# Ordering the two phases of the spatial-attention sums on the PE engine in a graph-attention kernel

A Trainium2 kernel in raw Bass, reviewed for correctness before it was run.

## The reference

~~~python
import numpy as np
import jax
import jax.numpy as jnp
def _softmax(x, axis=-1):
    return jax.nn.softmax(x, axis=axis)
def _gelu(x):
    return jax.nn.gelu(x, approximate=True)
def _silu(x):
    return jax.nn.silu(x)
def _sigmoid(x):
    return jax.nn.sigmoid(x)
def _layernorm(x, axis=-1, eps=1e-5):
    m = jnp.mean(x, axis=axis, keepdims=True)
    v = jnp.var(x, axis=axis, keepdims=True)
    return (x - m) / jnp.sqrt(v + eps)
def _scatter_add(tgt, idx, src, axis=0):
    return tgt.at[idx].add(src)
def _segment_sum(src, seg, n):
    return jax.ops.segment_sum(src, seg, n)
kernel_name = 'mk_conv_seq_d1_conv_nchw256_f40d03'
def setup_inputs(seed: int = 0):
    np.random.seed(seed)
    _w = jnp.asarray
    def _rec_inputs():
        import jax
        import jax.numpy as jnp
        _gk = jax.random.key(seed)
        x = 7.22e-05 + 1 * jax.random.normal(jax.random.fold_in(_gk, 1), (16, 256, 64, 32), jnp.float32)
        return x
    x = _rec_inputs()
    def _L0_conv_setup():
        import jax, jax.numpy as jnp
        import numpy as np
        B, C, H, W = (16, 256, 64, 32)
        HID = C // 8
        NEG = -9000000000000000.0
        def _spatial_adj(h, w):
            ii, jj = np.meshgrid(np.arange(h), np.arange(w), indexing='ij')
            pi, pj = (ii.reshape(-1), jj.reshape(-1))
            di = np.abs(pi[:, None] - pi[None, :])
            dj = np.abs(pj[:, None] - pj[None, :])
            return (di <= 1) & (dj <= 1) & ~((di == 0) & (dj == 0))
        def _channel_adj(c):
            i = np.arange(c)
            return np.abs(i[:, None] - i[None, :]) == 1
        def _bn_relu(y, g, b, m, v):
            inv = g / jnp.sqrt(v + 1e-05)
            return jax.nn.relu(y * inv[:, None, None] + (b - m * inv)[:, None, None])
        key = jax.random.key(seed)
        ks = jax.random.split(key, 12)
        return {'x': jax.random.normal(ks[0], (B, C, H, W), dtype=jnp.float32), 'wa': jax.random.normal(ks[1], (HID, C), dtype=jnp.float32) * 0.05, 'ga': jax.random.uniform(ks[2], (HID,), dtype=jnp.float32) + 0.5, 'ba': jax.random.normal(ks[3], (HID,), dtype=jnp.float32) * 0.1, 'ma': jnp.zeros((HID,), dtype=jnp.float32), 'va': jnp.ones((HID,), dtype=jnp.float32), 'ws': jax.random.normal(ks[4], (HID, C), dtype=jnp.float32) * 0.05, 'gs': jax.random.uniform(ks[5], (HID,), dtype=jnp.float32) + 0.5, 'bs': jax.random.normal(ks[6], (HID,), dtype=jnp.float32) * 0.1, 'ms': jnp.zeros((HID,), dtype=jnp.float32), 'vs': jnp.ones((HID,), dtype=jnp.float32), 'gama': jax.random.uniform(ks[7], (1,), dtype=jnp.float32)}
    _L0_conv_all = _L0_conv_setup()
    _L0_conv_in = {k: v for k, v in _L0_conv_all.items() if k in ('wa', 'ga', 'ba', 'ma', 'va', 'ws', 'gs', 'bs', 'ms', 'vs', 'gama', )}
    del _L0_conv_all
    return {
        "x": x,
        "L0_conv_wa": _L0_conv_in["wa"],
        "L0_conv_ga": _L0_conv_in["ga"],
        "L0_conv_ba": _L0_conv_in["ba"],
        "L0_conv_ma": _L0_conv_in["ma"],
        "L0_conv_va": _L0_conv_in["va"],
        "L0_conv_ws": _L0_conv_in["ws"],
        "L0_conv_gs": _L0_conv_in["gs"],
        "L0_conv_bs": _L0_conv_in["bs"],
        "L0_conv_ms": _L0_conv_in["ms"],
        "L0_conv_vs": _L0_conv_in["vs"],
        "L0_conv_gama": _L0_conv_in["gama"],
    }
def reference(x, L0_conv_wa, L0_conv_ga, L0_conv_ba, L0_conv_ma, L0_conv_va, L0_conv_ws, L0_conv_gs, L0_conv_bs, L0_conv_ms, L0_conv_vs, L0_conv_gama):
    import jax
    import jax.numpy as jnp
    def _L0_conv_ref(x, wa, ga, ba, ma, va, ws, gs, bs, ms, vs, gama):
        import jax, jax.numpy as jnp
        import numpy as np
        B, C, H, W = (16, 256, 64, 32)
        HID = C // 8
        NEG = -9000000000000000.0
        def _spatial_adj(h, w):
            ii, jj = np.meshgrid(np.arange(h), np.arange(w), indexing='ij')
            pi, pj = (ii.reshape(-1), jj.reshape(-1))
            di = np.abs(pi[:, None] - pi[None, :])
            dj = np.abs(pj[:, None] - pj[None, :])
            return (di <= 1) & (dj <= 1) & ~((di == 0) & (dj == 0))
        def _channel_adj(c):
            i = np.arange(c)
            return np.abs(i[:, None] - i[None, :]) == 1
        def _bn_relu(y, g, b, m, v):
            inv = g / jnp.sqrt(v + 1e-05)
            return jax.nn.relu(y * inv[:, None, None] + (b - m * inv)[:, None, None])
        b, c, h, w = x.shape
        n = h * w
        adj = jnp.asarray(_spatial_adj(h, w))
        cadj = jnp.asarray(_channel_adj(c))
        alpha = _bn_relu(jnp.einsum('bchw,oc->bohw', x, wa), ga, ba, ma, va)
        sigma = _bn_relu(jnp.einsum('bchw,oc->bohw', x, ws), gs, bs, ms, vs)
        xf = x.reshape(b, c, n)
        af = alpha.reshape(b, -1, n)
        sf = sigma.reshape(b, -1, n)
        att = jnp.einsum('bkn,bkm->bnm', af, sf)
        att = jax.nn.softmax(jnp.where(adj, att, NEG), axis=2)
        h_s = jnp.einsum('bnm,bcm->bcn', att, xf).reshape(b, c, h, w)
        Gc = jnp.einsum('bcn,bdn->bcd', xf, xf)
        catt = jax.nn.softmax(jnp.where(cadj, Gc, NEG), axis=2)
        h_p = jnp.einsum('bcd,bdn->bcn', catt, xf).reshape(b, c, h, w)
        h_prime = jax.nn.elu(h_s + h_p)
        return (1.0 - gama) * x + gama * h_prime
    def _gn(v, G=32, eps=1e-5):
        B_, C_, H_, W_ = v.shape
        g = v.reshape(B_, G, C_ // G, H_, W_)
        m = jnp.mean(g, axis=(2, 3, 4), keepdims=True)
        s = jnp.var(g, axis=(2, 3, 4), keepdims=True)
        return ((g - m) / jnp.sqrt(s + eps)).reshape(v.shape)
    def _ln_c(v, eps=1e-6):
        m = jnp.mean(v, axis=1, keepdims=True)
        s = jnp.var(v, axis=1, keepdims=True)
        return (v - m) / jnp.sqrt(s + eps)
    def _ln_t(v, eps=1e-5):
        m = jnp.mean(v, axis=-1, keepdims=True)
        s = jnp.var(v, axis=-1, keepdims=True)
        return (v - m) / jnp.sqrt(s + eps)
    def _to_tokens(v):
        B_, C_, H_, W_ = v.shape
        return v.reshape(B_, C_, H_ * W_).transpose(0, 2, 1)
    def _from_tokens(t, like):
        B_, C_, H_, W_ = like.shape
        return t.transpose(0, 2, 1).reshape(B_, C_, H_, W_)
    x = _L0_conv_ref(x, L0_conv_wa, L0_conv_ga, L0_conv_ba, L0_conv_ma, L0_conv_va, L0_conv_ws, L0_conv_gs, L0_conv_bs, L0_conv_ms, L0_conv_vs, L0_conv_gama)
    return x
_drawn_inputs = setup_inputs
def setup_inputs(seed=0):
    import zlib
    import numpy as np
    out = dict(_drawn_inputs(seed))
    spreads = {'L0_conv_ma': (0.0, 0.1),
     'L0_conv_va': (1.0, 0.6),
     'L0_conv_ms': (0.0, 0.3),
     'L0_conv_vs': (1.0, 0.594)}
    factors = {}
    for name, (base, spread) in spreads.items():
        noise = np.random.default_rng([zlib.crc32(name.encode()), seed]).standard_normal(out[name].shape)
        drawn = base * np.exp(spread * noise) if base else spread * noise
        out[name] = jnp.asarray(drawn.astype(out[name].dtype))
    for name, factor in factors.items():
        out[name] = (out[name] * factor).astype(out[name].dtype)
    return out
~~~

## The kernel before

This version failed with a data race:

~~~text
PsumBankConflict: PSUM bank conflict (core 0): PE WRITE(z01) and the earlier PE WRITE(z01) both use PSUM bank 5, partitions 0-31, and nothing orders them: the earlier instruction is PE instruction #202 and engine PE is only synchronized with PE instructions through #181. PSUM collision: two Tensor Engine matmuls from different row tiles (stationary operands at SBUF partitions 64 and 0, tiling mode 64x128) write the same PSUM bank quadrant (partitions 0-127 and 0-127) without ordering. The PE array runs different row tiles of one tiling mode concurrently; on trn2 this is NRT error 1004 (PSUM_COLLISION) at 4 or more fp32 columns per matmul and silently wrong sums at 1-2 columns. Order the two with a semaphore wait, or put them on different banks. (neuron-cc's scheduler fences such pairs, in a pass concourse does not run; Tile serializes the accesses to each PSUM bank.)
Prior Instruction I-4807 :  PE Matmult out=[dt.float32@z01_set+384:[[512, 128], [1, 128]]] in=[dt.float32@probs_t0_set+33152:[[512, 64], [1, 128]], dt.float32@upper0_set+279424:[[4352, 64], [1, 128]]] start_tensor_calc=False stop_tensor_calc=True tile_size=(64, 128) tile_position=(64, 0) 
Current Instruction I-4831 :  PE Matmult out=[dt.float32@z01_set:[[512, 128], [1, 64]]] in=[dt.float32@probs_t0_set:[[512, 64], [1, 64]], dt.float32@upper0_set+128:[[4352, 64], [1, 128]]] start_tensor_calc=False stop_tensor_calc=True tile_size=(64, 128) tile_position=(0, 0) 
~~~

~~~python
from contextlib import ExitStack
import concourse.bass as bass
from concourse import mybir
B, C, H, W = 16, 256, 64, 32
HID = C // 8
P = 128
HALF = C // P
N = H * W
QUARTERS = P // HID
QR = H // QUARTERS
QN = QR * W
WIN = 4 * W
KEYS = WIN // 2
GROUPS = N // WIN
GQ = GROUPS // QUARTERS
STEPS = B * QUARTERS
XBUFS = 3
BLENDS = 4
NEG = -9000000000000000.0
BAND = HID + 1
SHIFT = 64
EDGE, HALO = 128, 384
SPREAD = 112
NEARS = 4 * 16
C_ID, C_DOWN = 0, P
C_BAND = 2 * P
C_END = C_BAND + 3 * BAND
C_MASK = C_END + 4
MASKS = 6 * WIN
C_ALL = C_MASK + MASKS
V_GAMA, V_ONE, V_MINUS = 8, 9, 10
def graph_attention(nc, x, w_t, vectors, constants, out):
    fp32, bf16 = mybir.dt.float32, mybir.dt.bfloat16
    ALU = mybir.AluOpType
    ACT = mybir.ActivationFunctionType
    AX = mybir.AxisListType
    x_img = x.rearrange("b (p h) r w -> b p h (r w)", h=HALF)
    out_img = out.rearrange("b (p h) r w -> b p h (r w)", h=HALF)
    ctx = ExitStack()
    with ctx:
        def sb(name, shape, dt=fp32):
            return ctx.enter_context(nc.sbuf_tensor(name, shape, dt))
        def bank(name):
            return ctx.enter_context(nc.psum_tensor(name, [P, 512], fp32))
        def sem(name):
            return ctx.enter_context(nc.semaphore(name))
        xs = [sb(f"x{j}", [P, HALF, N + 2 * W]) for j in range(XBUFS)]
        near = [sb(f"near{j}", [P, HALF, N]) for j in range(2)]
        upper = [sb(f"upper{j}", [P, GROUPS + 1, C]) for j in range(2)]
        const = sb("const", [P, C_ALL])
        ident_b = sb("ident_b", [P, P], bf16)
        mask_b = sb("mask_b", [P, MASKS], bf16)
        wt = sb("wt", [P, HALF, 2 * HID])
        vec = sb("vec", [P, 11])
        bn = sb("bn", [P, 8, 2])
        mix = sb("mix", [P, 2])
        query = [sb(f"query{j}", [P, QN]) for j in range(2)]
        key = [sb(f"key{j}", [P, QN + 2 * W]) for j in range(2)]
        neg_max = [sb(f"neg_max{i}", [P, GQ]) for i in range(2)]
        row_sum = [sb(f"row_sum{i}", [P, GQ]) for i in range(2)]
        row_inv = [sb(f"row_inv{i}", [P, GQ]) for i in range(2)]
        probs = [sb(f"probs{i}", [P, GQ, WIN]) for i in range(2)]
        probs_t = [sb(f"probs_t{i}", [P, GQ * P]) for i in range(2)]
        band = sb("band", [P, 3, BAND])
        gram = sb("gram", [P, 3])
        gram_e = sb("gram_e", [P, 2, 2])
        pair_max = sb("pair_max", [P, 2])
        gram_d = sb("gram_d", [P, 2, 2])
        gram_x = sb("gram_x", [P, 2, 2])
        pair_sum = sb("pair_sum", [P, 2])
        pair_inv = sb("pair_inv", [P, 2])
        catt = sb("catt", [P, 2, 2])
        elu = [sb(f"elu{i}", [P, HALF, QN]) for i in range(2)]
        blend = [sb(f"blend{i}", [P, HALF, QN]) for i in range(BLENDS)]
        xp = bank("xp")
        score = bank("score")
        et = bank("et")
        gb = bank("gb")
        z = [[bank(f"z{i}{h}") for h in range(HALF)] for i in range(2)]
        const_in = sem("const_in")
        ident_in = sem("ident_in")
        x_in = [[sem(f"x_in{j}{q}") for q in range(QUARTERS)] for j in range(XBUFS)]
        near_in = [[sem(f"near_in{j}{q}") for q in range(QUARTERS)] for j in range(2)]
        stored = [sem(f"stored{i}") for i in range(BLENDS)]
        pads_done = sem("pads_done")
        near_zero = sem("near_zero")
        casts_done = sem("casts_done")
        bn_step = sem("bn_step")
        bn_var = sem("bn_var")
        bn_root = sem("bn_root")
        bn_done = sem("bn_done")
        z_open = sem("z_open")
        xt_done = sem("xt_done")
        xt_out = sem("xt_out")
        query_done = sem("query_done")
        query_out = sem("query_out")
        key_done = sem("key_done")
        key_out = sem("key_out")
        halo_done = sem("halo_done")
        halo_out = sem("halo_out")
        score_done = sem("score_done")
        max_done = sem("max_done")
        exp_done = sem("exp_done")
        inv_done = sem("inv_done")
        norm_done = sem("norm_done")
        pt_done = sem("pt_done")
        pt_out = sem("pt_out")
        gram_done = sem("gram_done")
        gram_step = sem("gram_step")
        gram_side = sem("gram_side")
        shift_done = sem("shift_done")
        gram_ready = sem("gram_ready")
        gram_exp = sem("gram_exp")
        catt_done = sem("catt_done")
        product_done = sem("product_done")
        mix_done = sem("mix_done")
        z_done = sem("z_done")
        ez_done = sem("ez_done")
        elu_done = sem("elu_done")
        gama_done = sem("gama_done")
        keep_done = sem("keep_done")
        blend_done = sem("blend_done")
        block = ctx.enter_context(nc.Block())
        ident = const[:, C_ID:C_ID + P]
        slots = range(-QUARTERS, STEPS + 3)
        def real(s):
            return 0 <= s < STEPS
        def cols(q):
            return slice(W + q * QN, W + (q + 1) * QN)
        @block.sync
        def _(sp):
            def load_x(b, q):
                if b >= XBUFS:
                    s = (b - XBUFS) * QUARTERS + q
                    sp.wait_ge(halo_done, b - XBUFS + 1)
                    sp.wait_ge(product_done, 2 * s + 2)
                    sp.wait_ge(keep_done, s + 1)
                    sp.wait_ge(near_in[(b - XBUFS) % 2][q], NEARS * ((b - XBUFS) // 2 + 1))
                sp.dma_start(xs[b % XBUFS][:, :, cols(q)], x_img[b][:, :, q * QN:(q + 1) * QN])\
                    .then_inc(x_in[b % XBUFS][q], 16)
            def build_near(b, q):
                sp.wait_ge(x_in[b % XBUFS][q], 16 * (b // XBUFS + 1))
                if b >= 2:
                    sp.wait_ge(mix_done, 2 * ((b - 2) * QUARTERS + q) + 2)
                j, signal = b % 2, near_in[b % 2][q]
                xb = xs[b % XBUFS]
                for lo, hi in ((0, SPREAD), (SPREAD, P - 1)):
                    sp.dma_start(near[j][lo + 1:hi + 1, 0, q * QN:(q + 1) * QN], xb[lo:hi, 1, cols(q)]).then_inc(signal, 16)
                    sp.dma_start(near[j][lo:hi, 1, q * QN:(q + 1) * QN], xb[lo + 1:hi + 1, 0, cols(q)]).then_inc(signal, 16)
            def store(s):
                sp.wait_ge(blend_done, s + 1)
                q = s % QUARTERS
                sp.dma_start(out_img[s // QUARTERS, :, :, q * QN:(q + 1) * QN], blend[s % BLENDS][:, :, :])\
                    .then_inc(stored[s % BLENDS], 16)
            sp.dma_start(const[:, 0:C_BAND], constants[:, 0:C_BAND]).then_inc(ident_in, 16)
            load_x(0, 0)
            sp.dma_start(vec[:, :], vectors).then_inc(const_in, 16)
            sp.dma_start(wt[:, :, :], w_t).then_inc(const_in, 16)
            for q in range(1, QUARTERS):
                load_x(0, q)
            sp.dma_start(const[:, C_BAND:], constants[:, C_BAND:]).then_inc(const_in, 16)
            sp.wait_ge(near_zero, 2)
            for t in slots:
                b, q = t // QUARTERS, t % QUARTERS
                if b + 2 < B:
                    load_x(b + 2, q)
                if b + 1 < B:
                    build_near(b + 1, q)
                if real(t - 3):
                    store(t - 3)
            for i in range(BLENDS):
                sp.wait_ge(stored[i], 16 * (STEPS // BLENDS))
        @block.gpsimd
        def _(pool):
            def keep_x(s):
                b, q = s // QUARTERS, s % QUARTERS
                if s == 0:
                    pool.wait_ge(bn_var, 1)
                pool.wait_ge(x_in[b % XBUFS][q], 16 * (b // XBUFS + 1))
                if s >= BLENDS:
                    pool.wait_ge(stored[s % BLENDS], 16 * (s // BLENDS))
                nc.gpsimd.tensor_scalar(blend[s % BLENDS][:, :, :], xs[b % XBUFS][:, :, cols(q)], mix[:, 0:1], mix[:, 1:2],
                                        ALU.mult, ALU.add).then_inc(keep_done, 1)
            def add_elu(s):
                pool.wait_ge(keep_done, s + 1)
                pool.wait_ge(gama_done, s + 1)
                nc.gpsimd.tensor_tensor(blend[s % BLENDS][:, :, :], elu[s % 2][:, :, :], blend[s % BLENDS][:, :, :],
                                        ALU.add).then_inc(blend_done, 1)
            for j in range(XBUFS):
                nc.gpsimd.memset(xs[j][:, :, 0:W], 0.0).then_inc(pads_done, 1)
                nc.gpsimd.memset(xs[j][:, :, W + N:], 0.0).then_inc(pads_done, 1)
            for j in range(2):
                nc.gpsimd.memset(near[j][:, :, :], 0.0).then_inc(near_zero, 1)
            for t in slots:
                if real(t - 1):
                    keep_x(t - 1)
                if real(t - 3):
                    add_elu(t - 3)
        @block.scalar
        def _(act):
            def move_xt(b, q, i):
                g = GQ * q + 2 * i
                act.wait_ge(xt_done, 2 * QUARTERS * b + 2 * q + i + 1)
                if b >= 2:
                    act.wait_ge(z_done, (b - 2) * QUARTERS + q + 1)
                nc.scalar.activation(upper[b % 2][:, g:g + 2, :], xp[:, :].rearrange("p (v c) -> p v c", v=2),
                                     ACT.Copy).then_inc(xt_out, 1)
            def move_query(b):
                act.wait_ge(query_done, b + 1)
                nc.scalar.activation(query[b % 2][:, :], gb[:, :], ACT.Relu, bias=bn[:, 7, 0:1], scale=bn[:, 6, 0:1])\
                    .then_inc(query_out, 1)
            def move_key(b):
                act.wait_ge(key_done, b + 1)
                nc.scalar.activation(key[b % 2][:, W:W + QN], gb[:, :], ACT.Relu, bias=bn[:, 7, 1:2],
                                     scale=bn[:, 6, 1:2]).then_inc(key_out, 1)
            def move_halo(b):
                act.wait_ge(halo_done, b + 1)
                nc.scalar.activation(key[b % 2][:, :].rearrange("p (r w) -> p r w", w=W)[:, 0:QR + 2:QR + 1, :],
                                     gb[:, HALO:HALO + 2 * W].rearrange("p (r w) -> p r w", w=W), ACT.Relu,
                                     bias=bn[:, 7, 1:2], scale=bn[:, 6, 1:2]).then_inc(halo_out, 1)
                if b >= 2:
                    act.wait_ge(z_done, (b - 1) * QUARTERS)
                nc.scalar.activation(upper[b % 2][0:KEYS, GROUPS, :], gb[0:KEYS, EDGE:EDGE + C], ACT.Copy)\
                    .then_inc(halo_out, 1)
            def exp_scores(s):
                act.wait_ge(max_done, s + 1)
                if s >= 2:
                    act.wait_ge(pt_done, s - 1)
                for v in range(GQ):
                    last = nc.scalar.activation(probs[s % 2][:, v, :], score[:, v * WIN:(v + 1) * WIN], ACT.Exp,
                                                bias=neg_max[s % 2][:, v:v + 1], accum_out=row_sum[s % 2][:, v:v + 1])
                last.then_inc(exp_done, 1)
            def exp_gram(b):
                act.wait_ge(gram_ready, b + 1)
                nc.scalar.activation(gram_x[:, :, :], gram_d[:, :, :], ACT.Exp).then_inc(gram_exp, 1)
            def weigh_own(s, h):
                b, q = s // QUARTERS, s % QUARTERS
                act.wait_ge(catt_done, b + 1)
                if s < 2:
                    act.wait_ge(z_open, 1)
                if s >= 2:
                    act.wait_ge(elu_done, 2 * (s - 2) + h + 1)
                nc.scalar.activation(z[s % 2][h][:, :], xs[b % XBUFS][:, 1 - h, cols(q)], ACT.Identity,
                                     scale=catt[:, h, 1 - h:2 - h], bias=vec[:, V_ONE:V_ONE + 1]).then_inc(product_done, 1)
            def exp_z(s, h):
                act.wait_ge(z_done, s + 1)
                if s >= 2:
                    act.wait_ge(blend_done, s - 1)
                nc.scalar.activation(elu[s % 2][:, h, :], z[s % 2][h][:, :], ACT.Exp, bias=vec[:, V_MINUS:V_MINUS + 1])\
                    .then_inc(ez_done, 1)
            def times_gama(s):
                act.wait_ge(elu_done, 2 * s + 2)
                nc.scalar.activation(elu[s % 2][:, :, :], elu[s % 2][:, :, :], ACT.Identity,
                                     scale=vec[:, V_GAMA:V_GAMA + 1]).then_inc(gama_done, 1)
            act.wait_ge(bn_var, 1)
            nc.scalar.activation(bn[:, 1, :], bn[:, 0, :], ACT.Sqrt).then_inc(bn_root, 1)
            act.wait_ge(bn_done, 1)
            for t in slots:
                b, q = t // QUARTERS, t % QUARTERS
                if b + 1 < B:
                    move_xt(b + 1, q, 0)
                for h in range(HALF):
                    if real(t - 3):
                        exp_z(t - 3, h)
                if real(t):
                    exp_scores(t)
                if b + 1 < B:
                    move_xt(b + 1, q, 1)
                if q == 1 and 0 <= b < B:
                    exp_gram(b)
                if q == 2 and b + 1 < B:
                    move_query(b + 1)
                if q == 3 and b + 1 < B:
                    move_key(b + 1)
                for h in range(HALF):
                    if real(t - 1):
                        weigh_own(t - 1, h)
                if real(t - 3):
                    times_gama(t - 3)
                if q == 3 and b + 1 < B:
                    move_halo(b + 1)
        @block.vector
        def _(dve):
            steps = [0]
            def chain(ins):
                steps[0] += 1
                ins.then_inc(bn_step, 1)
                dve.wait_ge(bn_step, steps[0])
            gram_steps = [0]
            def then(ins):
                gram_steps[0] += 1
                ins.then_inc(gram_step, 1)
                dve.wait_ge(gram_step, gram_steps[0])
            def maxima(s):
                dve.wait_ge(score_done, s + 1)
                nc.vector.reduce_max(neg_max[s % 2][:, :], score[:, :].rearrange("p (v m) -> p v m", m=WIN), AX.X,
                                     negate=True).then_inc(max_done, 1)
            def normalise(s):
                dve.wait_ge(exp_done, s + 1)
                nc.vector.reciprocal(row_inv[s % 2][:, :], row_sum[s % 2][:, :]).then_inc(inv_done, 1)
                dve.wait_ge(inv_done, s + 1)
                nc.vector.tensor_tensor(probs[s % 2][:, :, :], probs[s % 2][:, :, :],
                                        row_inv[s % 2][:, :].unsqueeze(2).to_broadcast([P, GQ, WIN]),
                                        ALU.mult).then_inc(norm_done, 1)
            def move_probs(s):
                dve.wait_ge(pt_done, s + 1)
                if s >= 2:
                    dve.wait_ge(z_done, s - 1)
                nc.vector.tensor_copy(probs_t[s % 2][:, :], et[:, :]).then_inc(pt_out, 1)
            def mix_channels(s, h):
                b, q = s // QUARTERS, s % QUARTERS
                dve.wait_ge(near_in[b % 2][q], NEARS * (b // 2 + 1))
                dve.wait_ge(product_done, 2 * s + h + 1)
                zh = z[s % 2][h]
                nc.vector.scalar_tensor_tensor(zh[:, :], near[b % 2][:, h, q * QN:(q + 1) * QN], catt[:, h, h:h + 1],
                                               zh[:, :], ALU.mult, ALU.add).then_inc(mix_done, 1)
            def elu_out(s, h):
                dve.wait_ge(ez_done, 2 * s + h + 1)
                nc.vector.scalar_tensor_tensor(elu[s % 2][:, h, :], elu[s % 2][:, h, :], 1.0, z[s % 2][h][:, :],
                                               ALU.min, ALU.max).then_inc(elu_done, 1)
            def gram_pick(b):
                dve.wait_ge(gram_done, b + 1)
                then(nc.vector.tensor_tensor(band[:, :, :], const[:, C_BAND:C_BAND + 3 * BAND]
                                             .rearrange("p (l k) -> p l k", l=3),
                                             gb[:, 0:BAND].unsqueeze(1).to_broadcast([P, 3, BAND]),
                                             ALU.mult))
                nc.vector.reduce_sum(gram[:, :], band[:, :, :], AX.X).then_inc(gram_side, 1)
            def gram_softmax_in(b):
                dve.wait_ge(gram_side, b + 1)
                flat = gram_e[:, :, :].rearrange("p s l -> p (s l)")
                nc.vector.tensor_tensor(flat[:, 0:3], gram[:, :], const[:, C_END:C_END + 3], ALU.add)
                dve.wait_ge(shift_done, b + 1)
                then(nc.vector.tensor_tensor(flat[:, 3:4], gb[:, SHIFT:SHIFT + 1], const[:, C_END + 3:C_END + 4],
                                             ALU.add))
                then(nc.vector.reduce_max(pair_max[:, :], gram_e[:, :, :], AX.X))
                nc.vector.tensor_tensor(gram_d[:, :, :], gram_e[:, :, :],
                                        pair_max[:, :].unsqueeze(2).to_broadcast([P, 2, 2]),
                                        ALU.subtract).then_inc(gram_ready, 1)
            def gram_softmax_out(b):
                dve.wait_ge(gram_exp, b + 1)
                then(nc.vector.reduce_sum(pair_sum[:, :], gram_x[:, :, :], AX.X))
                then(nc.vector.reciprocal(pair_inv[:, :], pair_sum[:, :]))
                nc.vector.tensor_tensor(catt[:, :, :], gram_x[:, :, :],
                                        pair_inv[:, :].unsqueeze(2).to_broadcast([P, 2, 2]),
                                        ALU.mult).then_inc(catt_done, 1)
            dve.wait_ge(ident_in, 16)
            nc.vector.tensor_copy(ident_b[:, :], ident).then_inc(casts_done, 1)
            dve.wait_ge(const_in, 48)
            nc.vector.tensor_copy(mask_b[:, :], const[:, C_MASK:C_MASK + MASKS]).then_inc(casts_done, 1)
            part = vec[:, 0:8].rearrange("p (s n) -> p n s", s=2)
            chain(nc.vector.tensor_scalar(bn[:, 0, :], part[:, 3, :], 1e-5, None, ALU.add))
            nc.vector.tensor_scalar(mix[:, 0:1], vec[:, 8:9], -1.0, 1.0, ALU.mult, ALU.add)
            nc.vector.tensor_scalar(mix[:, 1:2], vec[:, 8:9], -1.0, None, ALU.mult).then_inc(bn_var, 1)
            dve.wait_ge(bn_root, 1)
            chain(nc.vector.reciprocal(bn[:, 2, :], bn[:, 1, :]))
            chain(nc.vector.tensor_tensor(bn[:, 3, :], bn[:, 0, :], bn[:, 2, :], ALU.mult))
            chain(nc.vector.tensor_tensor(bn[:, 4, :], bn[:, 1, :], bn[:, 3, :], ALU.add))
            chain(nc.vector.tensor_scalar(bn[:, 3, :], bn[:, 4, :], 0.5, None, ALU.mult))
            chain(nc.vector.reciprocal(bn[:, 5, :], bn[:, 3, :]))
            chain(nc.vector.tensor_tensor(bn[:, 6, :], part[:, 0, :], bn[:, 5, :], ALU.mult))
            chain(nc.vector.tensor_tensor(bn[:, 2, :], part[:, 2, :], bn[:, 6, :], ALU.mult))
            nc.vector.tensor_tensor(bn[:, 7, :], part[:, 1, :], bn[:, 2, :], ALU.subtract).then_inc(bn_done, 1)
            for t in slots:
                b, q = t // QUARTERS, t % QUARTERS
                if q == 1 and 0 <= b < B:
                    gram_softmax_in(b)
                if real(t):
                    maxima(t)
                for h in range(HALF):
                    if real(t - 3):
                        elu_out(t - 3, h)
                if q == 1 and 0 <= b < B:
                    gram_softmax_out(b)
                if real(t):
                    normalise(t)
                if q == 0 and 0 <= b < B:
                    gram_pick(b)
                if real(t - 1):
                    move_probs(t - 1)
                for h in range(HALF):
                    if real(t - 1):
                        mix_channels(t - 1, h)
        @block.tensor
        def _(pe):
            def mm(o, l, r, start, stop, **kw):
                return nc.tensor.matmul(o, l, r, start=start, stop=stop, skip_group_check=True, **kw)
            def transpose_x(b, q, i):
                xb = xs[b % XBUFS]
                pe.wait_ge(x_in[b % XBUFS][q], 16 * (b // XBUFS + 1))
                if b + q + i > 0:
                    pe.wait_ge(xt_out, 2 * QUARTERS * b + 2 * q + i)
                for v in range(2):
                    at0 = (GQ * q + 2 * i + v) * WIN
                    for h in range(HALF):
                        last = nc.tensor.transpose(xp[:, v * C + h * P:v * C + (h + 1) * P], xb[:, h, at0:at0 + WIN], ident)
                last.then_inc(xt_done, 1)
            def project(b, weights, signal):
                xb = xs[b % XBUFS]
                for h in range(HALF):
                    for q in range(QUARTERS):
                        last = mm(gb[q * HID:(q + 1) * HID, :], wt[:, h, weights], xb[:, h, cols(q)],
                                  h == 0, h == HALF - 1, tile_position=(0, q * HID))
                last.then_inc(signal, 1)
            def project_query(b):
                pe.wait_ge(x_in[b % XBUFS][QUARTERS - 1], 16 * (b // XBUFS + 1))
                if b > 0:
                    pe.wait_ge(gram_ready, b)
                project(b, slice(0, HID), query_done)
            def project_key(b):
                pe.wait_ge(query_out, b + 1)
                project(b, slice(HID, 2 * HID), key_done)
            def edges(b):
                xb = xs[b % XBUFS]
                pe.wait_ge(key_out, b + 1)
                for h in range(HALF):
                    nc.tensor.transpose(gb[0:KEYS, EDGE + h * P:EDGE + (h + 1) * P],
                                        xb[:, h, GROUPS * WIN:GROUPS * WIN + KEYS], ident)
                for h in range(HALF):
                    rows = xb[:, h, :].rearrange("p (r w) -> p r w", w=W)
                    for q in range(QUARTERS):
                        last = mm(gb[q * HID:(q + 1) * HID, HALO:HALO + 2 * W], wt[:, h, HID:],
                                  rows[:, q * QR:q * QR + QR + 2:QR + 1, :],
                                  h == 0, h == HALF - 1, tile_position=(0, q * HID))
                last.then_inc(halo_done, 1)
            def gram_band(b):
                pe.wait_ge(xt_out, 2 * QUARTERS * (b + 1))
                pe.wait_ge(halo_out, 2 * (b + 1))
                for g in range(GROUPS + 1):
                    k = P if g < GROUPS else KEYS
                    for blk in range(P // HID):
                        mine, other = blk * HID, P + blk * HID - 1
                        last = mm(gb[mine:mine + HID, 0:BAND], upper[b % 2][0:k, g, mine:mine + HID],
                                  upper[b % 2][0:k, g, other:other + BAND], g == 0, g == GROUPS, tile_position=(0, mine))
                last.then_inc(gram_done, 1)
            def shift_gram(b):
                pe.wait_ge(gram_side, b + 1)
                mm(gb[:, SHIFT:SHIFT + 1], const[:, C_DOWN:C_DOWN + P], gram[:, 0:1], True, True)\
                    .then_inc(shift_done, 1)
            def scores(s):
                b, q = s // QUARTERS, s % QUARTERS
                pe.wait_ge(halo_out, 2 * (b + 1))
                if s > 0:
                    pe.wait_ge(exp_done, s)
                m0 = (q > 0) * WIN + (q == QUARTERS - 1) * WIN
                mm(score[:, :], ident_b[:, :], mask_b[:, m0:m0 + GQ * WIN], True, False)
                rows = slice(q * HID, (q + 1) * HID)
                for v in range(GQ):
                    k0 = v * WIN
                    own = query[b % 2][rows, k0:k0 + KEYS]
                    low = query[b % 2][rows, k0 + KEYS:k0 + WIN]
                    mm(score[0:64, k0:k0 + WIN], own, key[b % 2][rows, k0:k0 + WIN],
                       False, True, tile_position=(q * HID, 0))
                    mm(score[64:P, k0:k0 + KEYS], low, key[b % 2][rows, k0 + WIN:k0 + WIN + KEYS],
                       False, True, tile_position=(q * HID, 64))
                    last = mm(score[64:P, k0 + KEYS:k0 + WIN], low, key[b % 2][rows, k0 + KEYS:k0 + WIN],
                              False, True, tile_position=(q * HID, 64))
                last.then_inc(score_done, 1)
            def transpose_probs(s):
                pe.wait_ge(norm_done, s + 1)
                if s > 0:
                    pe.wait_ge(pt_out, s)
                for v in range(GQ):
                    last = nc.tensor.transpose(et[:, v * P:(v + 1) * P], probs[s % 2][:, v, :], ident)
                last.then_inc(pt_done, 1)
            def z_sums(s, phase):
                b, q = s // QUARTERS, s % QUARTERS
                if phase == 0:
                    pe.wait_ge(pt_out, s + 1)
                    pe.wait_ge(mix_done, 2 * s + 2)
                up, pt = upper[b % 2], probs_t[s % 2]
                def add(row, h, g, lo, hi):
                    return mm(z[s % 2][h][:, lo:hi], up[row:row + KEYS, GQ * q + g, h * P:(h + 1) * P],
                              pt[row:row + KEYS, lo:hi], False, True, tile_position=(row, 0))
                even, odd = phase, 1 - phase
                add(0, even, 0, 0, KEYS)
                for g in range(GQ):
                    add(64, odd, g, g * WIN, (g + 1) * WIN)
                    last = add(0, even, g + 1, g * WIN + KEYS, min((g + 1) * WIN + KEYS, QN))
                if phase == 1:
                    last.then_inc(z_done, 1)
            pe.wait_ge(ident_in, 16)
            pe.wait_ge(pads_done, 2 * XBUFS)
            for t in slots:
                b, q = t // QUARTERS, t % QUARTERS
                if b + 1 < B:
                    transpose_x(b + 1, q, 0)
                if t == 0:
                    pe.wait_ge(casts_done, 2)
                    for i in range(2):
                        for h in range(HALF):
                            last = mm(z[i][h][:, :], ident_b[:, :], mask_b[:, 0:QN], True, True)
                    last.then_inc(z_open, 1)
                if q == 0 and real(t - 2):
                    z_sums(t - 2, 0)
                if real(t):
                    scores(t)
                if q == 0 and 0 <= b < B:
                    gram_band(b)
                if q > 0 and real(t - 2):
                    z_sums(t - 2, 0)
                if b + 1 < B:
                    transpose_x(b + 1, q, 1)
                if real(t - 1):
                    transpose_probs(t - 1)
                if q == 2 and b + 1 < B:
                    if b < 0:
                        pe.wait_ge(const_in, 48)
                    project_query(b + 1)
                if q == 3 and b + 1 < B:
                    project_key(b + 1)
                if real(t - 2):
                    z_sums(t - 2, 1)
                if q == 0 and 0 <= b < B:
                    shift_gram(b)
                if q == 3 and b + 1 < B:
                    edges(b + 1)
def shape_constants():
    import numpy as np
    const = np.zeros((P, C_ALL), np.float32)
    i = np.arange(P)
    const[i, C_ID + i] = 1.0
    const[i[1:], C_DOWN + i[:-1]] = 1.0
    const[i, C_BAND + i % HID] = 1.0
    const[0, C_BAND] = 0.0
    for n in range(1, 3):
        const[i, C_BAND + n * BAND + i % HID + 1] = 1.0
    const[0, C_END] = NEG
    const[P - 1, C_END + 3] = NEG
    kind, query_row, query_col = i // KEYS, (i // W) % 2 + 1, i % W
    key_row, key_col = np.arange(WIN) // W, np.arange(WIN) % W
    key_row = (key_row + 2 * kind[:, None]) % 4
    di = abs(query_row[:, None] - key_row)
    dj = abs(query_col[:, None] - key_col)
    near = (di <= 1) & (dj <= 1) & ~((di == 0) & (dj == 0))
    for n in range(6):
        inside = np.ones((P, WIN), bool)
        if n == 0:
            inside &= ~((kind[:, None] == 0) & (key_row == 0))
        if n == 5:
            inside &= ~((kind[:, None] == 1) & (key_row == 3))
        const[:, C_MASK + n * WIN:C_MASK + (n + 1) * WIN] = np.where(near & inside, 0.0, NEG)
    return const
def kernel(**inputs):
    import numpy as np
    import concourse.bacc as bacc
    from concourse.bass_utils import run_bass_kernel_spmd
    a = {name.replace("L0_conv_", ""): np.asarray(v) for name, v in inputs.items()}
    w_t = np.concatenate([a["wa"], a["ws"]], axis=0).T.reshape(P, HALF, 2 * HID)
    norms = np.stack([a[n + s] for s in "as" for n in "gbmv"], axis=1)
    vectors = np.concatenate([np.tile(norms, (QUARTERS, 1)), np.tile(a["gama"].reshape(1, 1), (P, 1)),
                              np.tile(np.array([[1.0, -1.0]], np.float32), (P, 1))], axis=1)
    arrays = {"x_dram": a["x"], "w_dram": w_t, "vectors_dram": vectors, "constants_dram": shape_constants()}
    arrays = {name: np.ascontiguousarray(v) for name, v in arrays.items()}
    nc = bacc.Bacc("TRN2", target_bir_lowering=False, num_devices=1)
    args = [nc.dram_tensor(name, v.shape, mybir.dt.from_np(v.dtype), kind="ExternalInput").ap()
            for name, v in arrays.items()]
    out = nc.dram_tensor("out_dram", (B, C, H, W), mybir.dt.float32, kind="ExternalOutput").ap()
    graph_attention(nc, *args, out)
    result = run_bass_kernel_spmd(nc, [arrays], core_ids=[0])
    return result.results[0]["out_dram"]
~~~

## The change

Each step adds the attention-weighted pixels into two PSUM banks, one per channel half, using two 64-row tiles of the PE array so that both work at once on different banks. The first phase pairs row tile 0 with half 0 and row tile 64 with half 1, and the second phase swaps them. A new semaphore, `z_half`, is raised by the last matmul of the first phase and awaited before the second, so that a bank passes from one row tile to the other only after its earlier writes have finished. `z_done` is still raised at the end of the second phase for the engines that read the sums.

~~~diff
--- before.py
+++ after.py
@@ -113,8 +113,9 @@
         gram_exp = sem("gram_exp")
         catt_done = sem("catt_done")
         product_done = sem("product_done")
         mix_done = sem("mix_done")
+        z_half = sem("z_half")
         z_done = sem("z_done")
         ez_done = sem("ez_done")
         elu_done = sem("elu_done")
         gama_done = sem("gama_done")
@@ -466,8 +467,10 @@
                 b, q = s // QUARTERS, s % QUARTERS
                 if phase == 0:
                     pe.wait_ge(pt_out, s + 1)
                     pe.wait_ge(mix_done, 2 * s + 2)
+                else:
+                    pe.wait_ge(z_half, s + 1)
                 up, pt = upper[b % 2], probs_t[s % 2]
                 def add(row, h, g, lo, hi):
                     return mm(z[s % 2][h][:, lo:hi], up[row:row + KEYS, GQ * q + g, h * P:(h + 1) * P],
                               pt[row:row + KEYS, lo:hi], False, True, tile_position=(row, 0))
@@ -475,10 +478,9 @@
                 add(0, even, 0, 0, KEYS)
                 for g in range(GQ):
                     add(64, odd, g, g * WIN, (g + 1) * WIN)
                     last = add(0, even, g + 1, g * WIN + KEYS, min((g + 1) * WIN + KEYS, QN))
-                if phase == 1:
-                    last.then_inc(z_done, 1)
+                last.then_inc(z_done if phase else z_half, 1)
             pe.wait_ge(ident_in, 16)
             pe.wait_ge(pads_done, 2 * XBUFS)
             for t in slots:
                 b, q = t // QUARTERS, t % QUARTERS
~~~

## The check

The check is the build for the chip, then a run in the instruction-level simulator with its race detector on. The run must end, and the outputs must be finite and agree with the reference within bounds. The ways it can end:

A. it passes
B. a data race: two accesses to the same memory (SBUF, PSUM or DRAM) that nothing orders, a PSUM bank conflict among them
C. a semaphore race: a wait that different increments can meet, or an increment or clear that is not ordered with a wait and can change what the wait sees
D. deadlock or hang: instructions wait on each other for ever, whether the build finds the cycle, the simulator stops, or the run times out
E. NaN or inf turns up in an output or on the way
F. wrong values: finite, but they differ from the reference by more than the check allows
G. a read of memory that was never written or still holds another tile's data, or an access out of bounds
H. the build refuses the kernel: no space, an operand or instruction that the hardware rules do not allow, or a check of the builder such as low-precision accumulation
I. the chip stops the program with an error

## The review, before the run

**The reported conflict.** In phase 0, `add(64, odd, ...)` writes `z[s % 2][1]` from row tile 64. In phase 1, `add(0, even, ...)` writes the same bank from row tile 0.

Counting PE instructions up to t=2 gives 58 before t=0, then 94, 25, 4 and 13, or 194 in all. Phase 0 is therefore #195–203. The reported #202 is the last row-64 `add`, and `last` is #203. `z_half` rides on #203, and the detector speaks of PE being synchronized "through" an instruction number. The Trainium skill (TensorE page) also says matmuls complete in program order across tiles. `pe.wait_ge(z_half, s + 1)` thus covers #202, and it covers phase 0's row-0 writes to `z[.][0]` before phase 1's row-64 writes. Inside one phase the two row tiles use different banks.

**Counts.** `z_half` rises once per step. Phase 0 of s always precedes phase 1 of s, and phase 0 of s+1 follows both, at q == 0 too. The wait for s+1 has one possible increment. It is a PE wait on an earlier PE instruction, so it adds no cycle. `z_done` still rises once per step.

**z banks over steps.** The chain for one bank is `weigh_own`, `product_done`, `mix_channels`, `mix_done`, phase 0, phase 1, `z_done`, `exp_z`, `ez_done`, `elu_out`, `elu_done`, then `weigh_own(s+2)`. The thresholds 2s+h+1, 2s+2 and 2(s-2)+h+1 match the order of increments. Safe.

**Written bits.** The opening matmul has start=True over all 512 columns of all four z banks, and no later matmul starts there. ScalarE and VectorE writes leave the bits alone (PSUM page of the Trainium skill), so the sums add onto `weigh_own`'s data.

**Other banks, including slots the old run never reached.**
- `score`: `exp_done` orders steps, and one step uses a single row tile q*HID after the full-array mask matmul.
- `gb`: query, key, edges, band and shift are separated by `query_out`, `key_out`, `halo_out`, `gram_side` and `gram_ready`. All use row tile 0.
- `xp` and `et`: `xt_out` and `pt_out` guard reuse.

**SBUF reuse.**
- `upper`: `move_xt` waits for `z_done` of step (b-2, q), which also follows `gram_band(b-2)`. The edge group waits for 4(b-1).
- `probs_t`: waits for `z_done` s-1.
- `xs`: `load_x` waits for `halo_done`, `product_done`, `keep_done` and the full 64 of `near_in`, which covers every reader.
- `near`: waits for `mix_done` of batch b-2.
- `elu` and `blend`: `blend_done` and `stored` guard them.
- `catt`: rewritten only after `gram_exp`, which ACT raises after the previous batch's last `weigh_own`.

**Deadlock.** In slot t, PE phase 0 needs DVE and ACT work of slot t-1. `exp_z(t-3)` needs PE of slot t-1. `exp_scores(t)` needs `maxima(t)`, which DVE runs before `elu_out`. At q == 3, `move_halo` is last on ACT and `edges` last on PE. The slots run to t=66, where step 63 is stored. No cycle found.

**Values.** For g=3, `add(0, even, 4, 448, 512)` takes group 4q+4, at most 16, and reads only its 64 written partitions. The rotated key columns for the lower 64 queries match the mask and both `add` forms. z holds y+1, so max(min(exp(y),1), y+1) is elu+1, and `mix[:, 1:2]` = -gama removes the extra gama. Pixels outside the image are masked, every row keeps a neighbour, and maxima are subtracted before both softmax exps.

**Build.** One semaphore is added to about seventy, and operand shapes are unchanged.

**Least trust:** whether the detector lets #203, in row tile 0, stand for #202, in row tile 64. Its "through" wording supports this. Next come the slots from t=3 on, which the old run did not reach.

A 87%, B 5%, C 1%, D 2%, E 1%, F 2%, G 1%, H 1%, I 0%.

Forecast: A

## The result

The version passed the check. It also gave the right result on a Trainium2 chip.

## Why

**The bank handover, which stopped the earlier version.** Phase 0 writes `z[s % 2][1]` from row tile 64 through `add(64, odd, g, g * WIN, (g + 1) * WIN)`. Phase 1 writes the same bank from row tile 0. The earlier code left only PE program order between them, and the detector refused it.

The counts place the conflict. PE issues 58 matmuls and transposes before t=0, 94 in t=0 and 25 in t=1. In t=2 it first issues 4 transposes and 13 score matmuls, which makes 194. Phase 0 of step 0 is then #195–203.

The reported #202 is the g=3 row-64 `add`. Its offset agrees: 279424 = 64·4352 + 3·256 + 128. The reported "through #181" is the last transpose of `transpose_x(1, 2, 0)`. PE learns of it from the `xt_out` wait before the second `transpose_x` of that slot.

The change puts `last.then_inc(z_done if phase else z_half, 1)` on #203 and `pe.wait_ge(z_half, s + 1)` before phase 1. PE is then synchronized through #203, past #202. The same wait covers the opposite handover, row tile 0 to row tile 64 on `z[s % 2][0]`. The TensorE page of the Trainium skill says matmuls complete in program order, so an increment in row tile 0 can stand for a matmul in row tile 64.

Step 63 has the least between its phases. In t=65 no other PE matmul stands between its two phases.

**Counts and deadlock.** `z_half` rises once per step. The raising matmul precedes the wait in PE code in every slot, at q == 0 too, so the wait adds no cycle. A wait for `s` would have let step 0 through with nothing raised. Raising `z_done` in both phases would have doubled its count, and `exp_z` could then have read half-finished sums.

**Two row tiles inside one phase.** `even, odd = phase, 1 - phase` keeps the row tiles on different banks. Were both sent to one half, the conflict would return inside the phase.

**Next use of a z bank.** Step s+2 reaches the bank through `z_done`, `exp_z`, `elu_out`, `elu_done`, `weigh_own`, `mix_channels` and `pe.wait_ge(mix_done, 2 * s + 2)`. These engines share the bank in turn, and each hand-on has its semaphore.

**Adding onto engine-written data.** The `z_open` matmuls set the bits of all 512 columns in the four z banks, and no later matmul starts there. ScalarE and VectorE writes leave the bits alone (PSUM page of the Trainium skill), so `add` accumulates onto what `weigh_own` and `mix_channels` wrote. A `start=True` on a step's first `add` into a z bank would have thrown that data away.

**What is not settled.** Two simulator runs are shown: one stopped at the first conflict, the other passed. They single out the added wait, the only ordering change. The other orderings are explained by reading, and no variant with one of them removed is shown. The semaphore on another matmul of phase 0, and the cost of the wait in time, are not run.

## On a chip

A simulator pass by itself does not settle how two row tiles or two engines overlap in time in one quadrant of a PSUM bank on silicon; the PSUM page of the Trainium skill says such an overlap gives error 1004 or wrong data. Here that gap is narrowed by the reported correct run on a Trainium2 chip, whose number of repetitions is not shown. No run of the earlier version on a chip is shown.

## The review in hindsight

The forecast was right. The deciding step was "`z_half` rides on #203, and the detector speaks of PE being synchronized "through" an instruction number", joined with in-order completion across row tiles. That closed the place it trusted least, and the pass bears it out.

The count could have been anchored further. It yields #181 for the last transpose of `transpose_x(1, 2, 0)`, which is exactly the number in the earlier error, so the numbering was checkable at two points.

There are small flaws. "about seventy" semaphores is loose: the code had 64 and now has 65. The reuse list leaves out `probs`, guarded by `act.wait_ge(pt_done, s - 1)`, as well as `neg_max`, `query` and `key`. None of these changed the outcome.

## What to carry to other kernels

When row tiles of one tiling mode of the PE array swap PSUM banks between phases and write the same bank quadrant, PE program order alone is not accepted as an ordering: put an increment on the last matmul of the first phase and wait for it before the second, or put an explicit drain between them. Check that the increment is issued after every earlier write to the bank, that its count rises once per trip, and that the raising instruction precedes the wait in the same engine's code. Where a race report gives instruction numbers, count the instructions out, so that the new synchronization point can be shown to lie past the reported one.
